# A change to a kernel

A Trainium2 kernel in Tile for eight cores. Each change is traced through the code before it is run; then its result is given, and at the end why.

## The inputs

From the reference program:

~~~python
kernel_name = 'mk_adaln_d2_jaxref_r8_4d25de'
~~~

The reference program's inputs, by name, type and shape, before any split over the cores:

~~~text
L0_attn_x: bfloat16 [4, 1024, 128]
L0_attn_Wq: bfloat16 [128, 128]
L0_attn_bq: bfloat16 [128]
L0_attn_Wk: bfloat16 [128, 128]
L0_attn_bk: bfloat16 [128]
L0_attn_Wv: bfloat16 [128, 128]
L0_attn_bv: bfloat16 [128]
L0_attn_Wo: bfloat16 [128, 128]
L0_attn_bo: bfloat16 [128]
L0_attn_alpha: bfloat16 [16, 5]
L0_attn_phi: bfloat16 [16, 5]
L0_attn_temperature: bfloat16 [1]
L0_attn_gamma: bfloat16 [128]
L0_attn_beta: bfloat16 [128]
L0_ffn_Wg: bfloat16 [128, 16]
L0_ffn_bg: bfloat16 [16]
L0_ffn_W1: bfloat16 [16, 128, 512]
L0_ffn_b1: bfloat16 [16, 512]
L0_ffn_W2: bfloat16 [16, 512, 128]
L0_ffn_b2: bfloat16 [16, 128]
L0_c: bfloat16 [4, 128]
L0_wmod: bfloat16 [128, 768]
L1_attn_wq: bfloat16 [16, 64, 128]
L1_attn_wk: bfloat16 [16, 64, 128]
L1_attn_wv: bfloat16 [16, 64, 128]
L1_attn_wo: bfloat16 [128, 1024]
L1_ffn_router_weight: bfloat16 [128, 8]
L1_ffn_gate_up_proj: bfloat16 [8, 128, 256]
L1_ffn_gate_up_proj_bias: bfloat16 [8, 256]
L1_ffn_down_proj: bfloat16 [8, 128, 128]
L1_ffn_down_proj_bias: bfloat16 [8, 128]
L1_c: bfloat16 [4, 128]
L1_wmod: bfloat16 [128, 768]
~~~

## The kernel

This version passes the check below. Parts that the changes do not touch are left out, as marked.

~~~python
import numpy as np
import concourse.bass as bass
import concourse.tile as tile
from concourse import mybir
dt = mybir.dt
ALU = mybir.AluOpType
AF = mybir.ActivationFunctionType
AX = mybir.AxisListType
F32, BF, F16, I32, I16 = dt.float32, dt.bfloat16, dt.float16, dt.int32, dt.int16
NSLOT = 4
FREQS = [31.0, 37.0, 41.0, 43.0, 47.0]
NF = len(FREQS)
TURN = 65536.0
SIN_SCALE = float(np.float32(2.0 * np.pi / TURN * (1.0 - 2.0 ** -22)))
# ... lines 15 to 24 left out
def _tables():
    order = lambda r, t: (r // 2) * 8 + BLK[r % 2][t]
    sel = np.zeros((8, 4, 8, 4), np.float32)
    pb = np.zeros((8, 4), np.float32)
# ... lines 29 to 38 left out
def _consts():
    k = np.arange(128)
    ident = np.eye(128, dtype=np.float32)
# ... lines 42 to 45 left out
def kernel(tc, ins, outs):
    nc = tc.nc
    out = outs[0]
    V, S, P, T = nc.vector, nc.scalar, nc.gpsimd, nc.tensor
# ... lines 50 to 52 left out
    half = pid % 2
    ctx = []
    def enter(cm):
        v = cm.__enter__()
        ctx.append(cm)
        return v
    def leave():
        ctx.pop().__exit__(None, None, None)
    keep = enter(tc.sbuf_pool(name="keep", bufs=1))
    def ktile(shape, dtype, name):
        return keep.tile(shape, dtype, name=name)
    con = ktile([128, 144], F32, "con")
    ident = con[:, 0:128]
    hmask = con[:, 128:144]
    ident_b = ktile([128, 128], BF, "ident_b")
    ident_h = ktile([128, 128], F16, "ident_h")
    ust_b = ktile([128, 128], BF, "ust_b")
    caus_b = ktile([128, 128], BF, "caus_b")
    ones_b = ktile([128, 128], BF, "ones_b")
    frac_b = ktile([128, 128], BF, "frac_b")
    ones_f = ktile([128, 128], F32, "ones_f")
    mhalf = ktile([128, 8], F32, "mhalf")
    ctab = ktile([128, 136], F32, "ctab")
    x1 = ktile([128, 4, 128], F32, "x1")
    x2 = ktile([128, 4, 128], F32, "x2")
    acc = ktile([128, 4, 128], F32, "acc")
    h2T = ktile([128, 512], BF, "h2T")
    modc = ktile([128, 2, 4], F32, "modc")
    modr = ktile([128, 4, 128], F32, "modr")
    onehot = ktile([128, 4, 128], BF, "onehot")
    onehot_f = ktile([128, 4, 16], F32, "onehot_f")
    logit = ktile([128, 4, 16], F32, "logit")
    lmax = ktile([128, 4], F32, "lmax")
    pre = ktile([128, 4, 16], F32, "pre")
    cntm = ktile([128, 4, 16], BF, "cntm")
    every_c = ktile([128, 8, 64], BF, "every_c")
    A = ktile([128, 16, 128], F16, "A")
    wvT = ktile([128, 1024], BF, "wvT")
    woT = ktile([128, 8, 128], BF, "woT")
    def rsqrt(dst, src, eps, n):
        V.tensor_scalar(dst, src, eps, None, ALU.add)
        P.tensor_tensor(dst, dst, mhalf[:, 0:n], ALU.pow)
    def ln_rows(pool, src, n, outdt, name):
        st = pool.tile([128, n, 6], F32, name=name + "st")
        mv = pool.tile([128, n, 2], F32, name=name + "mv")
        for b in range(n):
            V.bn_stats(st[:, b, :], src[b])
            V.bn_aggr(mv[:, b, :], st[:, b, :])
        rs = pool.tile([128, n], F32, name=name + "rs")
        rsqrt(rs[:], mv[:, :, 1], 1e-5, n)
        xn = pool.tile([128, n, 128], outdt, name=name + "xn")
        for b in range(n):
            V.tensor_scalar(xn[:, b, :], src[b], mv[:, b, 0:1], rs[:, b:b + 1], ALU.subtract, ALU.mult)
        return xn
    l0 = enter(tc.sbuf_pool(name="l0", bufs=1))
    def ltile(shape, dtype, name):
        return l0.tile(shape, dtype, name=name)
    kT = ltile([128, 1024], F16, "kT")
    qs = ltile([128, 512], F16, "qs")
    vaug = ltile([128, 8, 16, 9], F16, "vaug")
    woT0 = ltile([128, 128], BF, "woT0")
    bob = ltile([128, 128], BF, "bob")
    pcol = ltile([128, 16, NF], F32, "pcol")
    acol = ltile([128, 80], F32, "acol")
    diag = ltile([128, 80, 128], BF, "diag")
    ones_h = ltile([128, 128], F16, "ones_h")
    wg_f = ltile([128, 16], F32, "wg_f")
    bg_f = ltile([128, 16], F32, "bg_f")
# ... lines 121 to 164 stand in the diff
    nc.sync.dma_start(out=wg_b[:, 16:32], in_=ins["L0_ffn_bg"][:].partition_broadcast(128))
    rq = g0.tile([128, 8, 128], BF, name="rq")
    rk = g0.tile([128, 8, 128], BF, name="rk")
    rv = g0.tile([128, 8, 128], BF, name="rv")
    ro = g0.tile([128, 1024], BF, name="ro")
# ... lines 170 to 176 stand in the diff
    V.tensor_copy(ident_h[:], ident)
    hT = g0.tile([128, 8, 128], F16, name="hT")
# ... lines 179 to 202 stand in the diff
        V.tensor_copy(mrs[:], mr[:, 0:256])
        V.tensor_scalar(sg[:], mrs[:], 0.0, 2.0, ALU.is_ge, ALU.mult)
        V.scalar_tensor_tensor(mra[:], mrs[:], -1.0, mrs[:], ALU.mult, ALU.max)
# ... lines 206 to 266 stand in the diff
        V.memset(ones_f[:], 1.0)
        V.memset(onehot[:], 0.0)
        V.tensor_copy(wg_f[:], wg_b[:, 0:16])
        V.tensor_copy(bg_f[:], wg_b[:, 16:32])
    def bg_res():
        V.tensor_tensor(GB0[:], modr[:, 0, :], gb_b[:, 0, :], ALU.mult)
        BB0 = g0.tile([128, 128], F32, name="BB0")
        V.tensor_tensor(BB0[:], modr[:, 0, :], gb_b[:, 1, :], ALU.mult)
        V.tensor_tensor(x1[:], xt[:, 0:4, :], BB0[:].unsqueeze(1).to_broadcast([128, 4, 128]), ALU.add)
    def bg_A(j):
        ap_ = ps_m.tile([128, 4, 128], F32, name="ap_", tag="m")
        for i in range(4):
            h = 8 * (j // 2) + 2 * i + j % 2
            p0 = 64 * (h % 2)
            T.matmul(ap_[:, i, :], rq[p0:p0 + 64, h // 2, :], rk[p0:p0 + 64, h // 2, :], start=True, stop=True)
        V.tensor_copy(A[:, 8 * (j // 2) + j % 2:8 * (j // 2) + 8:2, :], ap_[:])
    def bg_T(dst, src, i):
        tp_ = ps_m.tile([128, 4, 128], BF, name="tp_", tag="m")
        for j in range(4):
# ... lines 286 to 292 stand in the diff
    W = {}
# ... lines 294 to 300 stand in the diff
            V.reciprocal(den[:], den[:])
            o = pool.tile([128, n, 128], F16, name="o")
# ... lines 303 to 386 stand in the diff
        hp_ = 2 // n
        for h in range(0, 16, hp_):
# ... lines 389 to 402 stand in the diff
            i = p * len(hs) // 4
            k0 = p * npc - i * 8
            for c in range(npc):
# ... lines 406 to 417 stand in the diff
        gi, s0, n, hs = units[u]
        zp = live[u]["z"]
        w = 2048 // len(hs)
        for j in range(k):
            f = f0 + j
            for p in range(4):
                h = hs[512 * p // w]
                T.matmul(zp[:, 512 * p:512 * p + 512], diag[:, h * NF + f, :], sn[:, j, 512 * p:512 * p + 512], start=(f == 0), stop=(f == NF - 1))
    def sins(u, part):
# ... lines 427 to 433 stand in the diff
            S.activation(sn[:].rearrange("p f n -> p (f n)"), low(d["pb"], 2), AF.Sin, scale=SIN_SCALE)
            d["snb"] = sn
    avs = {}
    def av_init(gi):
        s0, n = groups[gi]
        av = ps_v.tile([128, 144 * n], F32, name="av", tag="av")
        for q in range(n):
            for kc in range(8):
                T.matmul(av[:, 144 * q:144 * q + 144], ones_h[:], vaug[:, kc].rearrange("p h d -> p (h d)"),
                         start=(q == 0 and kc == 0), stop=False, skip_group_check=True)
        avs[gi] = av
    def tanh(u):
        th = att.tile([128, 2048], F16, name="th", bufs=1)
        S.activation(th[:], live[u]["z"][:], AF.Tanh, scale=0.5)
        live[u]["th"] = th
    def avmm(u):
        gi, s0, n, hs = units[u]
        if gi not in avs:
            av_init(gi)
        av = avs[gi]
        th = live[u]["th"]
        nq = 128 * n
        for i, h in enumerate(hs):
            for q in range(n):
                for kc in range(8):
                    c0 = 1024 * i + nq * kc + 128 * q
                    T.matmul(av[:, 144 * q + 9 * h:144 * q + 9 * h + 9], th[:, c0:c0 + 128], vaug[:, kc, h, :],
                             start=False, stop=(h == 15 and kc == 7), skip_group_check=True)
        del live[u]
    def mk_diag(h):
        for f in range(NF):
# ... lines 465 to 550 stand in the diff
    every_h = l1.tile([128, 8, 512], F16, name="every_h")
    gup = l1.tile([128, 8, 256], BF, name="gup")
    dpw = l1.tile([128, 8, 128], BF, name="dpw")
    gubr = l1.tile([8, 256], BF, name="gubr")
    dbp = l1.tile([128, 128], BF, name="dbp")
    rw_b = l1.tile([128, 8], BF, name="rw_b")
    rw_f = l1.tile([128, 8], F32, name="rw_f")
    gbc = l1.tile([128, 2, 8], F32, name="gbc")
    qa = l1.tile([128, 16, 512], F16, name="qa")
    va = l1.tile([128, 8, 16, 65], F16, name="va")
    vam = l1.tile([128, 4, 16, 65], F16, name="vam")
    un = l1.tile([128, 4, 1024], F16, name="un")
    uT = l1.tile([128, 8, 512], F16, name="uT")
    den = l1.tile([128, 2, 16, 4], F32, name="den")
    x3 = l1.tile([128, 4, 128], F32, name="x3")
    wpad = l1.tile([128, 4, 128], F16, name="wpad")
    P.memset(va[:, :, :, 64:65], 1.0)
    P.memset(dbp[:], 0.0)
    P.memset(wpad[:], 0.0)
    nc.scalar.dma_start(out=gup[:], in_=ins["L1_ffn_gate_up_proj"].rearrange("e d f -> d e f"))
    nc.scalar.dma_start(out=dpw[:], in_=ins["L1_ffn_down_proj"].rearrange("e i d -> i e d"))
    nc.scalar.dma_start(out=gubr[:], in_=ins["L1_ffn_gate_up_proj_bias"][:, :])
    nc.scalar.dma_start(out=dbp[0:8, :], in_=ins["L1_ffn_down_proj_bias"][:, :])
    nc.scalar.dma_start(out=rw_b[:], in_=ins["L1_ffn_router_weight"][:, :])
    with tc.sbuf_pool(name="fm", bufs=1) as fm, tc.psum_pool(name="fmp", bufs=6) as fmp:
        gate = fm.tile([128, 4], F32, name="gate")
        ex = fm.tile([128, 4, 16], F32, name="ex")
        V.tensor_tensor(ex[:], logit[:], lmax[:].unsqueeze(2).to_broadcast([128, 4, 16]), ALU.subtract)
        S.activation(ex[:], ex[:], AF.Exp)
        V.tensor_reduce(gate[:], ex[:], AX.X, ALU.add)
        V.reciprocal(gate[:], gate[:])
# ... lines 582 to 590 stand in the diff
        V.tensor_reduce(pos[:], base[:], AX.X, ALU.add)
        V.scalar_tensor_tensor(gate[:], pos[:], 256.0, gate[:], ALU.is_lt, ALU.mult)
        for t in range(4):
            V.scalar_tensor_tensor(acc[:, t, :], acc[:, t, :], gate[:, t:t + 1], modr[:, 1, :], ALU.mult, ALU.mult)
        V.tensor_tensor(x2[:], x1[:], acc[:], ALU.add)
        xn = ln_rows(fm, [x2[:, t, :] for t in range(4)], 4, F16, "l1")
        tp = fmp.tile([128, 4, 128], F16, name="tp1", tag="m")
        for t in range(4):
            T.transpose(tp[:, t, :], xn[:, t, :], ident_h[:])
        V.tensor_scalar(h1T[:], tp[:].rearrange("p b t -> p (b t)"), modc[:, 1, 1:2], modc[:, 1, 0:1], ALU.mult, ALU.add)
        with tc.collective(replica_groups=GROUPS, shared_outs=[every_h[:]], sems=1) as cc:
            (recv,) = cc.sems
            cc.remote_dma_broadcast_einops(every_h[:], h1T[:], remote_sem=recv, repeat="R p f -> S p R f")
            cc.wait_inc(recv, 16, acquire=[every_h[:]])
        nc.sync.dma_start(out=h1P[:], in_=every_h[:, bass.ds(nc.s_assert_within(pid + 1 - 2 * half, 0, 7), 1), :].rearrange("p o f -> p (o f)"))
        keys = [h1T, h1P]
        flip = [0]
        def evac(dst, src):
            flip[0] += 1
            (S.copy if flip[0] % 2 else V.tensor_copy)(dst, src)
        for h in range(16):
            qp = fmp.tile([128, 512], F32, name="qp1", tag="m")
            T.matmul(qp[:], A[:, h, :], h1T[:], start=True, stop=True)
            evac(qa[:, h, :], qp[:])
        V.tensor_copy(rw_f[:], rw_b[:])
        gtp = fmp.tile([128, 2, 8], BF, name="gtp", tag="m")
        for i in range(2):
            T.transpose(gtp[:, i, :], gubr[:, i::2], ident_b[0:8, 0:8])
        V.tensor_copy(gbc[:, 0, :], gtp[:, 0, :])
        V.tensor_scalar(gbc[:, 1, :], gtp[:, 1, :], 1.0, None, ALU.add)
        for w in range(2):
            for j in range(2):
                for t in range(4):
                    vp = fmp.tile([128, 512], F32, name="vp1", tag="m")
                    T.matmul(vp[:], keys[w][:, 128 * t:128 * t + 128], wvT[:, 512 * j:512 * j + 512], start=True, stop=True)
                    evac(va[:, 4 * w + t, 8 * j:8 * j + 8, 0:64], vp[:].rearrange("p (h e) -> p h e", e=64))
                    if w == 1:
                        V.tensor_scalar(vam[:, t, 8 * j:8 * j + 8, :], va[:, 4 + t, 8 * j:8 * j + 8, :], ctab[:, 132 + t:133 + t], None, ALU.mult)
    PA = [(0, 0, 0), (0, 1, 512), (0, 3, 896), (0, 2, 1024), (1, 2, 1280)]
    PB = [(1, 0, 0), (1, 1, 512), (1, 3, 896)]
    with tc.sbuf_pool(name="l1a", bufs=2) as l1a, tc.psum_pool(name="l1sa", bufs=1) as l1sa, \
            tc.psum_pool(name="l1u", bufs=2) as l1u, tc.psum_pool(name="l1t", bufs=1) as l1t:
        st1 = {}
        def scores(h, part):
            w_ = 1536 if part == 0 else 1024
            sp = l1sa.tile([128, w_], F32, name=f"s{part}")
            for (w, t, c) in (PA, PB)[part]:
                n = 512 - 128 * t
                T.matmul(sp[:, c:c + n], keys[w][:, 128 * t:128 * t + 128], qa[:, h, 128 * t:512], start=True, stop=True, skip_group_check=True)
            pt = l1a.tile([128, w_], BF, name=f"p{part}")
            S.activation(pt[:], sp[:], AF.Exp, scale=0.125)
            if part == 0:
                dv = pt[:].rearrange("p (a b) -> p a b", b=512)[:, :, 0:128]
                P.affine_select(out=dv, in_=dv, pattern=[[0, 3], [1, 128]], compare_op=ALU.is_ge, fill=0.0, base=0, channel_multiplier=-1)
                dv = pt[:, 896:1024]
                P.affine_select(out=dv, in_=dv, pattern=[[1, 128]], compare_op=ALU.is_ge, fill=0.0, base=0, channel_multiplier=-1)
# ... lines 647 to 662 left out
        def untr(c, pool):
            tp = pool.tile([128, 4, 128], F16, name="ut")
# ... lines 665 to 685 left out
    with tc.sbuf_pool(name="ck", bufs=1) as ck, tc.psum_pool(name="ckp", bufs=2) as ckp:
# ... lines 687 to 697 left out
    with tc.If(flag < 1):
        with tc.sbuf_pool(name="sl", bufs=2) as sl, tc.psum_pool(name="slp", bufs=1) as slp, tc.psum_pool(name="slm", bufs=1) as slm:
            pbm = sl.tile([128, 4, 128], BF, name="pbm", bufs=1)
            V.tensor_copy(pbm[:], ctab[:, 128:132].unsqueeze(2).to_broadcast([128, 4, 128]))
            for h in range(16):
                for t in range(4):
# ... lines 704 to 714 left out
                    for w in range(2):
                        for b in range(t + 1):
                            tp = slm.tile([128, 128], F16, name="ts")
# ... lines 718 to 727 left out
    with tc.sbuf_pool(name="ff", bufs=2) as ff, tc.sbuf_pool(name="ff1", bufs=1) as ff1, tc.psum_pool(name="ffp", bufs=7) as ffp, \
            tc.psum_pool(name="ffd", bufs=1) as ffd:
        xn = ln_rows(ff1, [x3[:, t, :] for t in range(4)], 4, F32, "f1")
        tp = ffp.tile([128, 4, 128], F32, name="tp3", tag="m")
# ... lines 732 to 737 left out
        lp = ffp.tile([128, 4, 8], F32, name="lp3", tag="m")
# ... lines 739 to 792 left out
        with tc.collective(replica_groups=GROUPS, shared_outs=[every_o[:]], sems=1) as cc:
            (recv,) = cc.sems
            cc.remote_dma_broadcast_einops(every_o[:], fin[:].rearrange("p t d -> p (t d)"), remote_sem=recv, repeat="R p f -> S p R f")
            cc.wait_inc(recv, 16, acquire=[every_o[:]])
        ov = out.rearrange("b (u s p) d -> p b u s d", u=2, s=4)
        ev = every_o[:].rearrange("p (b w) (u o d) -> p b w u o d", w=2, u=2, o=2)
# ... lines 799 to 804 left out
~~~

## The check

Each version is built for the chip and then run in the instruction-level simulator with its race detector on. The run must end, and the outputs must be finite and agree with the reference within bounds. A version can fail by a data race, a semaphore race, a deadlock, NaN or inf, wrong values, a read of memory that it has not written, or a refusal by the build. The simulator fills memory that was never written with NaN and refuses most reads of bytes that still belong to an earlier tile. Tile gives a tile its slot at its first write; tiles of one tag take their slots in the order in which the code first writes them, while other ready work may be reordered; a deadlock over slots is found when the kernel is built. The race detector takes semaphore waits and drains, with what follows from them, as order. Queue order serves between TensorE's matmuls and transposes, except in the row-tile case below; on another engine it does not order a compute instruction's write after an earlier compute instruction's read, whatever the distance. It also counts as data races, when nothing orders them, two engines on one PSUM bank and 32-partition quadrant, reads included; two matmuls from different row tiles of one tiling mode into one bank and quadrant; and two Pool instructions in which different Q7 cores both read or both write the same 16 partitions, the cores being counted from each operand's start partition. A wait on an engine's compute instruction covers its earlier compute instructions. Most reads of SBUF or PSUM bytes last written under another tensor's name are refused, padding included.

## Change 1, to the kernel above

~~~diff
--- before.py
+++ after.py
@@ -121,44 +121,49 @@
     GB0 = ltile([128, 128], F32, "GB0")
     hm = ltile([128, 16], F32, "hm")
     att = enter(tc.sbuf_pool(name="att", bufs=1))
-    ps_z = enter(tc.psum_pool(name="ps_z", bufs=1))
-    ps_s = enter(tc.psum_pool(name="ps_s", bufs=2))
-    ps_v = enter(tc.psum_pool(name="ps_v", bufs=1))
-    ps_m = enter(tc.psum_pool(name="ps_m", bufs=1))
+    pcx = []
+    def penter(cm):
+        pcx.append(cm)
+        return cm.__enter__()
+    ps_m = penter(tc.psum_pool(name="ps_m", bufs=1))
+    ps_v = penter(tc.psum_pool(name="ps_v", bufs=1))
+    ps_s = penter(tc.psum_pool(name="ps_s", bufs=2))
+    ps_z = penter(tc.psum_pool(name="ps_z", bufs=1))
     g0 = enter(tc.sbuf_pool(name="g0", bufs=1))
+    P.memset(mhalf[:], -0.5)
     x = ins["L0_attn_x"]
     xt = g0.tile([128, 8, 128], BF, name="xt")
-    own = [half, 3 - half, 4 + half, 7 - half]
-    par = [1 - half, 2 + half, 5 - half, 6 + half]
     cc_t = g0.tile([128, 2], BF, name="cc_t")
     nc.scalar.dma_start(out=cc_t[:, 0:1], in_=ins["L0_c"].rearrange("a d -> d a"))
     wmod = [g0.tile([128, 768], BF, name=f"wmod{i}") for i in range(2)]
     nc.scalar.dma_start(out=wmod[0][:], in_=ins["L0_wmod"][:, :])
     nc.gpsimd.dma_start(out=con[:], in_=cons[:, 0:144])
     wqkvo = g0.tile([128, 4, 128], BF, name="wqkvo")
-    for i, n in enumerate(("Wq", "Wk", "Wv", "Wo")):
+    xv = x[0].rearrange("(u s p) d -> p u s d", u=2, s=4)
+    xd = xt[:].rearrange("p (w u o) d -> p w u o d", w=2, u=2)
+    for w, o, blk in ((0, 0, half), (0, 1, 3 - half), (1, 0, 1 - half), (1, 1, 2 + half)):
+        nc.sync.dma_start(out=xd[:, w, :, o, :], in_=xv[:, :, bass.ds(blk, 1), :].rearrange("p u s d -> p u (s d)"))
+    for i, n in ((0, "Wq"), (1, "Wk")):
         nc.gpsimd.dma_start(out=wqkvo[:, i, :], in_=ins["L0_attn_" + n][:, :])
-    for t in range(4):
-        nc.sync.dma_start(out=xt[:, t, :], in_=x[0, bass.ds(own[t] * 128, 128), :])
-    for t in range(4):
-        nc.sync.dma_start(out=xt[:, 4 + t, :], in_=x[0, bass.ds(par[t] * 128, 128), :])
     bcol_b = g0.tile([128, 2], BF, name="bcol_b")
     for i, n in enumerate(("bq", "bk")):
         nc.scalar.dma_start(out=bcol_b[:, i:i + 1], in_=ins["L0_attn_" + n][:].unsqueeze(1))
     apb = g0.tile([128, 161], BF, name="apb")
-    nc.scalar.dma_start(out=apb[:, 80:160], in_=ins["L0_attn_phi"].rearrange("h f -> (h f)").partition_broadcast(128))
-    nc.scalar.dma_start(out=apb[:, 160:161], in_=ins["L0_attn_temperature"][:].partition_broadcast(128))
+    nc.gpsimd.dma_start(out=apb[:, 160:161], in_=ins["L0_attn_temperature"][:].partition_broadcast(128))
+    nc.gpsimd.dma_start(out=apb[:, 80:160], in_=ins["L0_attn_phi"].rearrange("h f -> (h f)").partition_broadcast(128))
     nc.gpsimd.dma_start(out=apb[:, 0:80], in_=ins["L0_attn_alpha"].rearrange("h f -> (h f)").partition_broadcast(128))
+    nc.sync.dma_start(out=cc_t[:, 1:2], in_=ins["L1_c"].rearrange("a d -> d a"))
+    nc.sync.dma_start(out=wmod[1][:], in_=ins["L1_wmod"][:, :])
+    for i, n in ((2, "Wv"), (3, "Wo")):
+        nc.sync.dma_start(out=wqkvo[:, i, :], in_=ins["L0_attn_" + n][:, :])
     bvb = g0.tile([128, 128], BF, name="bvb")
-    nc.gpsimd.dma_start(out=bvb[:], in_=ins["L0_attn_bv"][:].partition_broadcast(128))
+    nc.sync.dma_start(out=bvb[:], in_=ins["L0_attn_bv"][:].partition_broadcast(128))
     cmat = g0.tile([128, 256], F32, name="cmat")
     nc.sync.dma_start(out=cmat[:], in_=cons[:, 144:400])
     nc.sync.dma_start(out=bob[:], in_=ins["L0_attn_bo"][:].partition_broadcast(128))
     gb_b = g0.tile([128, 2, 128], BF, name="gb_b")
     nc.sync.dma_start(out=gb_b[:, 0, :], in_=ins["L0_attn_gamma"][:].partition_broadcast(128))
     nc.sync.dma_start(out=gb_b[:, 1, :], in_=ins["L0_attn_beta"][:].partition_broadcast(128))
-    nc.sync.dma_start(out=cc_t[:, 1:2], in_=ins["L1_c"].rearrange("a d -> d a"))
-    nc.sync.dma_start(out=wmod[1][:], in_=ins["L1_wmod"][:, :])
     nc.sync.dma_start(out=ctab[:], in_=tabs[bass.ds(pid, 1), :].rearrange("o f -> (o f)").partition_broadcast(128))
     wg_b = g0.tile([128, 32], BF, name="wg_b")
     nc.sync.dma_start(out=wg_b[:, 0:16], in_=ins["L0_ffn_Wg"][:, :])
@@ -170,7 +175,8 @@
     for t_, n in ((rq, "wq"), (rk, "wk"), (rv, "wv")):
         nc.sync.dma_start(out=t_[:], in_=ins["L1_attn_" + n].rearrange("(a two) e d -> (two e) a d", two=2))
     nc.sync.dma_start(out=ro[:], in_=ins["L1_attn_wo"][:, :])
-    P.memset(mhalf[:], -0.5)
+    manual = tc.manual_schedule(engines={mybir.EngineType.PE, mybir.EngineType.DVE, mybir.EngineType.Activation})
+    manual.__enter__()
     P.memset(ones_h[:], 1.0)
     P.memset(vaug[:, :, :, 8:9], 1.0)
     V.tensor_copy(ident_b[:], ident)
@@ -179,24 +185,27 @@
     sc = g0.tile([128, 2], F32, name="sc")
     sch = g0.tile([128, 2, 2], BF, name="sch")
     sch32 = g0.tile([128, 2], F32, name="sch32")
-    def mod_cols(l):
+    def mod_silu(l):
         S.activation(sc[:, l:l + 1], cc_t[:, l:l + 1], AF.Silu)
+    def mod_split(l):
         V.tensor_copy(sch[:, 0, l:l + 1], sc[:, l:l + 1])
         V.tensor_copy(sch32[:, l:l + 1], sch[:, 0, l:l + 1])
         V.tensor_tensor(sch[:, 1, l:l + 1], sc[:, l:l + 1], sch32[:, l:l + 1], ALU.subtract)
+    def mod_mm(l):
         mp = ps_m.tile([128, 512], F32, name="mp", tag="m")
         for j, i in enumerate((0, 1, 3, 4)):
             for k in range(2):
                 T.matmul(mp[:, j:j + 1], wmod[l][:, 128 * i:128 * i + 128], sch[:, k, l:l + 1], start=(k == 0), stop=(k == 1))
         V.tensor_copy(modc[:, l, :], mp[:, 0:4])
         V.tensor_scalar(modc[:, l, 1::2], modc[:, l, 1::2], 1.0, None, ALU.add)
+    reps = [g0.tile([128, 2, 128], BF, name=f"rep{l}") for l in range(2)]
+    def mod_rep(l):
+        V.tensor_copy(reps[l][:], sch[:, :, l:l + 1].to_broadcast([128, 2, 128]))
     def mod_rows(l):
-        rep = g0.tile([128, 2, 128], BF, name="rep")
-        V.tensor_copy(rep[:], sch[:, :, l:l + 1].to_broadcast([128, 2, 128]))
         mr = ps_m.tile([128, 512], F32, name="mr", tag="m")
         for j, i in enumerate((2, 5)):
             for k in range(2):
-                T.matmul(mr[:, 128 * j:128 * j + 128], rep[:, k, :], wmod[l][:, 128 * i:128 * i + 128], start=(k == 0), stop=(k == 1))
+                T.matmul(mr[:, 128 * j:128 * j + 128], reps[l][:, k, :], wmod[l][:, 128 * i:128 * i + 128], start=(k == 0), stop=(k == 1))
         sg = g0.tile([128, 256], F32, name="sg")
         mrs = g0.tile([128, 256], F32, name="mrs")
         mra = g0.tile([128, 256], F32, name="mra")
@@ -206,61 +215,80 @@
         V.tensor_scalar(mra[:], mra[:], 0.25, None, ALU.max)
         V.scalar_tensor_tensor(modr[:, 2 * l:2 * l + 2, :].rearrange("p a d -> p (a d)"), sg[:], -1.0, mra[:], ALU.add, ALU.mult)
     with tc.sbuf_pool(name="pro", bufs=1) as pro:
-        mod_cols(0)
         st = pro.tile([128, 8, 6], F32, name="st")
         mv = pro.tile([128, 8, 2], F32, name="mv")
         rs = pro.tile([128, 8], F32, name="rs")
         xn = pro.tile([128, 8, 128], F16, name="xn")
-        wt = pro.tile([128, 4, 128], BF, name="wt")
-        wp = ps_z.tile([128, 4, 128], BF, name="wp", tag="z")
-        for i in range(4):
+        wt = pro.tile([128, 2, 128], BF, name="wt")
+        bcol = pro.tile([128, 2], F32, name="bcol")
+        tmp = pro.tile([128, 2], F32, name="tmp")
+        def stats(j, o):
+            for b in (4 * j + o, 4 * j + 2 + o):
+                V.bn_stats(st[:, b, :], xt[:, b, :])
+            for b in (4 * j + o, 4 * j + 2 + o):
+                V.bn_aggr(mv[:, b, :], st[:, b, :])
+        def norm(j):
+            for b in range(4 * j, 4 * j + 4):
+                V.tensor_scalar(xn[:, b, :], xt[:, b, :], mv[:, b, 0:1], rs[:, b:b + 1], ALU.subtract, ALU.mult)
+            tp = ps_s.tile([128, 4, 128], F16, name="tp", tag="s")
+            for b in range(4):
+                T.transpose(tp[:, b, :], xn[:, 4 * j + b, :], ident_h[:])
+            return tp
+        def hmod(j, tp):
+            V.tensor_scalar(hT[:, 4 * j:4 * j + 4, :], tp[:], modc[:, 0, 1:2], modc[:, 0, 0:1], ALU.mult, ALU.add)
+            return hT[:, 4 * j:4 * j + 4, :].rearrange("p b t -> p (b t)")
+        wp = ps_z.tile([128, 2, 128], BF, name="wp", tag="z")
+        for i in range(2):
             T.transpose(wp[:, i, :], wqkvo[:, i, :], ident_b[:])
+        mod_silu(0)
         S.copy(wt[:], wp[:])
-        bcol = pro.tile([128, 2], F32, name="bcol")
-        V.tensor_copy(bcol[:], bcol_b[:])
-        tmp = pro.tile([128, 2], F32, name="tmp")
+        stats(0, 0)
+        mod_split(0)
+        stats(0, 1)
+        rsqrt(rs[:, 0:4], mv[:, 0:4, 1], 1e-5, 4)
+        stats(1, 0)
+        mod_mm(0)
+        stats(1, 1)
+        rsqrt(rs[:, 4:8], mv[:, 4:8, 1], 1e-5, 4)
         V.tensor_copy(tmp[:, 0:1], apb[:, 160:161])
         V.scalar_tensor_tensor(tmp[:, 1:2], tmp[:, 0:1], -1.0, tmp[:, 0:1], ALU.mult, ALU.max)
         V.tensor_scalar(tmp[:, 1:2], tmp[:, 1:2], 0.1, float(np.sqrt(8.0)), ALU.add, ALU.mult)
         V.reciprocal(tmp[:, 1:2], tmp[:, 1:2])
         V.tensor_scalar(hm[:], hmask, tmp[:, 1:2], None, ALU.mult)
+        V.tensor_copy(bcol[:], bcol_b[:])
+        tp0 = norm(0)
+        tp1 = norm(1)
+        h0 = hmod(0, tp0)
+        qp = ps_s.tile([128, 512], F32, name="qp", tag="s")
+        T.matmul(qp[:], wt[:, 0, :], h0, start=True, stop=True)
+        h1 = hmod(1, tp1)
+        kp0 = ps_m.tile([128, 512], F32, name="kp", tag="m")
+        T.matmul(kp0[:], wt[:, 1, :], h0, start=True, stop=True)
+        V.tensor_scalar(qs[:], qp[:], bcol[:, 0:1], None, ALU.add)
+        S.activation(kT[:, 0:512], kp0[:], AF.Identity, bias=bcol[:, 1:2])
+        kp1 = ps_z.tile([128, 512], F32, name="kp1", tag="z")
+        T.matmul(kp1[:], wt[:, 1, :], h1, start=True, stop=True)
+        S.activation(kT[:, 512:1024], kp1[:], AF.Identity, bias=bcol[:, 1:2])
+        mod_silu(1)
         ap2 = apb[:, 80:160].rearrange("p (h f) -> p h f", f=NF)
-        ptmp = pro.tile([128, 16], F32, name="ptmp")
         V.tensor_scalar(pcol[:], ap2, float(TURN / (2.0 * np.pi)), None, ALU.mult)
         for f in range(1, NF):
             V.scalar_tensor_tensor(pcol[:, :, f], pcol[:, :, 0], -float(FREQS[0] / FREQS[f]), pcol[:, :, f], ALU.mult, ALU.add)
-        for j in range(2):
-            for b in range(4 * j, 4 * j + 4):
-                V.bn_stats(st[:, b, :], xt[:, b, :])
-                V.bn_aggr(mv[:, b, :], st[:, b, :])
-            rsqrt(rs[:, 4 * j:4 * j + 4], mv[:, 4 * j:4 * j + 4, 1], 1e-5, 4)
-            for b in range(4 * j, 4 * j + 4):
-                V.tensor_scalar(xn[:, b, :], xt[:, b, :], mv[:, b, 0:1], rs[:, b:b + 1], ALU.subtract, ALU.mult)
-            tp = ps_s.tile([128, 4, 128], F16, name="tp", tag="s")
-            for b in range(4):
-                T.transpose(tp[:, b, :], xn[:, 4 * j + b, :], ident_h[:])
-            V.tensor_scalar(hT[:, 4 * j:4 * j + 4, :], tp[:], modc[:, 0, 1:2], modc[:, 0, 0:1], ALU.mult, ALU.add)
-            hj = hT[:, 4 * j:4 * j + 4, :].rearrange("p b t -> p (b t)")
-            if j == 0:
-                qp = ps_s.tile([128, 512], F32, name="qp", tag="s")
-                T.matmul(qp[:], wt[:, 0, :], hj, start=True, stop=True)
-                V.tensor_scalar(qs[:], qp[:], bcol[:, 0:1], None, ALU.add)
-            kp = ps_m.tile([128, 512], F32, name="kp", tag="m")
-            T.matmul(kp[:], wt[:, 1, :], hj, start=True, stop=True)
-            S.activation(kT[:, 512 * j:512 * j + 512], kp[:], AF.Identity, bias=bcol[:, 1:2])
-        def vproj(j):
-            vp = ps_m.tile([128, 4, 128], F32, name="vp", tag="m")
-            for b in range(4):
-                T.matmul(vp[:, b, :], hT[:, 4 * j + b, :], wt2[:, 0, :], start=True, stop=True)
-            for b in range(4):
-                V.tensor_tensor(vaug[:, 4 * j + b, :, 0:8], vp[:, b, :].rearrange("p (h d) -> p h d", d=8),
-                                bvb[:].rearrange("p (h d) -> p h d", d=8), ALU.add)
-        wt2 = g0.tile([128, 1, 128], BF, name="wt2")
-        V.tensor_copy(wt2[:, 0, :], wt[:, 2, :])
-        V.tensor_copy(woT0[:], wt[:, 3, :])
-        V.tensor_copy(acol[:], apb[:, 0:80])
+    wt2 = g0.tile([128, 128], BF, name="wt2")
+    def bg_wvo():
+        wp_ = ps_m.tile([128, 2, 128], BF, name="wp_", tag="m")
+        for i in range(2):
+            T.transpose(wp_[:, i, :], wqkvo[:, 2 + i, :], ident_b[:])
+        V.tensor_copy(wt2[:], wp_[:, 0, :])
+        V.tensor_copy(woT0[:], wp_[:, 1, :])
+    def vproj(j):
+        vp = ps_m.tile([128, 4, 128], F32, name="vp", tag="m")
+        for b in range(4):
+            T.matmul(vp[:, b, :], hT[:, 4 * j + b, :], wt2[:], start=True, stop=True)
+        for b in range(4):
+            V.tensor_tensor(vaug[:, 4 * j + b, :, 0:8], vp[:, b, :].rearrange("p (h d) -> p h d", d=8),
+                            bvb[:].rearrange("p (h d) -> p h d", d=8), ALU.add)
     def bg_consts():
-        V.tensor_copy(ust_b[:], cmat[:, 0:128])
         V.tensor_copy(caus_b[:], cmat[:, 128:256])
         V.memset(ones_b[:], 1.0)
         V.memset(frac_b[:], 1.0 / 128.0)
@@ -286,7 +314,11 @@
             T.transpose(tp_[:, j, :], src(4 * i + j), ident_b[:])
         V.tensor_copy(dst[:, 512 * i:512 * i + 512], tp_[:].rearrange("p a b -> p (a b)"))
     woTf = woT[:].rearrange("p a b -> p (a b)")
-    bg0 = [bg_consts, lambda: mod_cols(1), lambda: mod_rows(0), lambda: mod_rows(1), bg_res]
+    def bg_split():
+        V.tensor_copy(ust_b[:], cmat[:, 0:128])
+        mod_split(1)
+        mod_rep(0)
+    bg0 = [bg_wvo, lambda: vproj(0), lambda: vproj(1), bg_split, bg_consts, lambda: mod_mm(1), lambda: (mod_rows(0), mod_rep(1)), lambda: mod_rows(1), bg_res]
     bg0 += [lambda j=j: bg_A(j) for j in range(4)]
     bg0 += [lambda i=i: bg_T(wvT, lambda k: rv[:, k, :], i) for i in range(2)]
     bg0 += [lambda i=i: bg_T(woTf, lambda k: ro[:, 128 * k:128 * k + 128], i) for i in range(2)]
@@ -294,7 +326,7 @@
     def post(s0, n, av, pool, pm):
         st_ = {}
         sl = slice(s0, s0 + n)
-        def p1():
+        def pa():
             den = pool.tile([128, n, 16], F32, name="den")
             avv = av[:].rearrange("p (q h d) -> p q h d", q=n, h=16)
             V.tensor_scalar(den[:], avv[:, :, :, 8], 2e-10, None, ALU.add)
@@ -303,84 +335,108 @@
             for q in range(n):
                 V.tensor_tensor(o[:, q, :].rearrange("p (h d) -> p h d", d=8), avv[:, q, :, 0:8], den[:, q, :].unsqueeze(2).to_broadcast([128, 16, 8]), ALU.mult)
             st_["o"] = o
-        def p2():
+        def pb():
             op = pm([128, n, 128], F16, "op")
             for q in range(n):
                 T.transpose(op[:, q, :], st_["o"][:, q, :], ident_h[:])
-            oT = pool.tile([128, n, 128], F16, name="oT")
-            V.tensor_copy(oT[:], op[:])
-            wo = pm([128, n, 128], F32, "wo")
-            for q in range(n):
-                T.matmul(wo[:, q, :], oT[:, q, :], woT0[:], start=True, stop=False)
-                T.matmul(wo[:, q, :], frac_b[:], bob[:], start=False, stop=True)
-            xn = ln_rows(pool, [wo[:, q, :] for q in range(n)], n, F32, "pa")
+            st_["oT"] = pool.tile([128, n, 128], F16, name="oT")
+            V.tensor_copy(st_["oT"][:], op[:])
+        def stat(src, nm):
+            st = pool.tile([128, n, 6], F32, name=nm + "st")
+            mv = pool.tile([128, n, 2], F32, name=nm + "mv")
+            for q in range(n):
+                V.bn_stats(st[:, q, :], src(q))
+            for q in range(n):
+                V.bn_aggr(mv[:, q, :], st[:, q, :])
+            rs = pool.tile([128, n], F32, name=nm + "rs")
+            rsqrt(rs[:], mv[:, :, 1], 1e-5, n)
+            st_[nm] = (mv, rs)
+        def norm(src, nm):
+            mv, rs = st_[nm]
+            xn = pool.tile([128, n, 128], F32, name=nm + "xn")
+            for q in range(n):
+                V.tensor_scalar(xn[:, q, :], src(q), mv[:, q, 0:1], rs[:, q:q + 1], ALU.subtract, ALU.mult)
+            return xn
+        def pc():
+            st_["wo"] = pm([128, n, 128], F32, "wo")
+            for q in range(n):
+                T.matmul(st_["wo"][:, q, :], st_["oT"][:, q, :], woT0[:], start=True, stop=False)
+                T.matmul(st_["wo"][:, q, :], frac_b[:], bob[:], start=False, stop=True)
+            stat(lambda q: st_["wo"][:, q, :], "pa")
+        def pd():
+            xn = norm(lambda q: st_["wo"][:, q, :], "pa")
             V.tensor_tensor(xn[:], xn[:], GB0[:].unsqueeze(1).to_broadcast([128, n, 128]), ALU.mult)
             V.tensor_tensor(x1[:, sl, :], xn[:], x1[:, sl, :], ALU.add)
-        def p3():
-            xm = ln_rows(pool, [x1[:, s0 + q, :] for q in range(n)], n, F32, "pb")
+            stat(lambda q: x1[:, s0 + q, :], "pb")
+        def pe():
+            st_["xm"] = norm(lambda q: x1[:, s0 + q, :], "pb")
+        def pf():
             mp = pm([128, n, 128], F32, "mp2")
             for q in range(n):
-                T.transpose(mp[:, q, :], xm[:, q, :], ident)
+                T.transpose(mp[:, q, :], st_["xm"][:, q, :], ident)
             h2f = pool.tile([128, n, 128], F32, name="h2f")
             V.tensor_scalar(h2f[:], mp[:], modc[:, 0, 3:4], modc[:, 0, 2:3], ALU.mult, ALU.add)
             V.tensor_copy(h2T[:, 128 * s0:128 * (s0 + n)], h2f[:].rearrange("p q t -> p (q t)"))
+            st_["h2f"] = h2f
+        def pg():
             lp = pm([128, n, 16], F32, "lp")
             for q in range(n):
-                T.matmul(lp[:, q, :], h2f[:, q, :], wg_f[:], start=True, stop=True)
+                T.matmul(lp[:, q, :], st_["h2f"][:, q, :], wg_f[:], start=True, stop=True)
             V.tensor_tensor(logit[:, sl, :], lp[:], bg_f[:].unsqueeze(1).to_broadcast([128, n, 16]), ALU.add)
             V.tensor_reduce(lmax[:, sl], logit[:, sl, :], AX.X, ALU.max)
-            for q in range(n):
-                s = s0 + q
-                V.tensor_scalar(onehot_f[:, s, :], logit[:, s, :], lmax[:, s:s + 1], None, ALU.is_ge)
+            V.tensor_tensor(onehot_f[:, sl, :], logit[:, sl, :], lmax[:, sl].unsqueeze(2).to_broadcast([128, n, 16]), ALU.is_ge)
             V.tensor_copy(onehot[:, sl, 0:16], onehot_f[:, sl, :])
-        def p4():
-            cp = pm([128, 2, n, 16], F32, "cp")
-            for q in range(n):
-                T.matmul(cp[:, 0, q, :], ones_b[:], onehot[:, s0 + q, 0:16], start=True, stop=True)
-                T.matmul(cp[:, 1, q, :], ust_b[:], onehot[:, s0 + q, 0:16], start=True, stop=True)
-            V.tensor_copy(cntm[:, sl, :], cp[:, 0])
-            V.tensor_copy(pre[:, sl, :], cp[:, 1])
-        return [p1, p2, p3, p4]
-    def moe(s, pool, pm, act):
+        def ph():
+            cp = pm([128, 512], F32, "cp")
+            for q in range(n):
+                T.matmul(cp[:, 16 * q:16 * q + 16], ones_b[:], onehot[:, s0 + q, 0:16], start=True, stop=True)
+                T.matmul(cp[:, 32 + 16 * q:48 + 16 * q], ust_b[:], onehot[:, s0 + q, 0:16], start=True, stop=True)
+                T.matmul(cp[:, 128 + 128 * q:256 + 128 * q], onehot[:, s0 + q, :], ident_b[:], start=True, stop=True)
+            V.tensor_copy(cntm[:, sl, :].rearrange("p q e -> p (q e)"), cp[:, 0:16 * n])
+            V.tensor_copy(W["ohT"][:, sl, :].rearrange("p q e -> p (q e)"), cp[:, 128:128 + 128 * n])
+            V.tensor_copy(pre[:, sl, :].rearrange("p q e -> p (q e)"), cp[:, 32:32 + 16 * n])
+        return [pa, pb, pc, pd, pe, pf, pg, ph]
+    def moe_mask(s, r, hmk, pm):
+        mk = pm([128, 4, 128], F32, "mk")
+        for j in range(4):
+            e = 4 * r + j
+            T.matmul(mk[:, j, :], onehot[:, s, e:e + 1].to_broadcast([128, 128]), ident_b[:], start=True, stop=True)
+        V.tensor_tensor(hmk[:, 4 * r:4 * r + 4, :], mk[:], h2T[:, 128 * s:128 * s + 128].unsqueeze(1).to_broadcast([128, 4, 128]), ALU.mult)
+    def moe_hid(s, H, hmk, lo, hi):
+        for e in range(lo, hi):
+            for c in range(4):
+                T.matmul(H[:, c, :], W["w1"][:, e, 128 * c:128 * c + 128], hmk[:, e, :], start=(e == 0 and c == 0), stop=False, skip_group_check=True)
+        if hi == 16:
+            for c in range(4):
+                T.matmul(H[:, c, :], W["b1p"][:, 128 * c:128 * c + 128], W["ohT"][:, s, :], start=False, stop=(c == 3), skip_group_check=True)
+    def moe_y(s, r, hid, pm):
+        yp = pm([128, 4, 128], F32, "yp")
+        for k in range(4):
+            T.matmul(yp[:], hid[:, k, :], W["w2"][:, 4 * r:4 * r + 4, k, :], start=(k == 0), stop=False)
+        T.matmul(yp[:], W["ohT"][:, s, :], W["b2p"][:].unsqueeze(1).to_broadcast([128, 4, 128]), start=False, stop=True)
+        return yp
+    def moe(s, pool, pm):
         st_ = {}
-        w1, w2, b1p, b2p = W["w1"], W["w2"], W["b1p"], W["b2p"]
         def mA(r):
             if r == 0:
                 st_["hm"] = pool.tile([128, 16, 128], BF, name="hmk")
-                ot = pm([128, 128], BF, "ot")
-                T.transpose(ot[:], onehot[:, s, :], ident_b[:])
-                st_["ohT"] = pool.tile([128, 128], BF, name="ohT")
-                V.tensor_copy(st_["ohT"][:], ot[:])
-            mk = pm([128, 4, 128], F32, "mk")
-            for j in range(4):
-                e = 4 * r + j
-                T.matmul(mk[:, j, :], onehot[:, s, e:e + 1].to_broadcast([128, 128]), ident_b[:], start=True, stop=True)
-            V.tensor_tensor(st_["hm"][:, 4 * r:4 * r + 4, :], mk[:], h2T[:, 128 * s:128 * s + 128].unsqueeze(1).to_broadcast([128, 4, 128]), ALU.mult)
+            moe_mask(s, r, st_["hm"], pm)
         def mH(r):
             if r == 0:
                 st_["H"] = pm([128, 4, 128], F32, "H")
-            H = st_["H"]
-            for j in range(4):
-                e = 4 * r + j
-                for c in range(4):
-                    T.matmul(H[:, c, :], w1[:, e, 128 * c:128 * c + 128], st_["hm"][:, e, :], start=(e == 0 and c == 0), stop=False, skip_group_check=True)
-            if r == 3:
-                for c in range(4):
-                    T.matmul(H[:, c, :], b1p[:, 128 * c:128 * c + 128], st_["ohT"][:], start=False, stop=(c == 3), skip_group_check=True)
+            moe_hid(s, st_["H"], st_["hm"], 8 * r, 8 * r + 8)
+            if r == 1:
                 st_["hid"] = pool.tile([128, 4, 128], BF, name="hid")
-                V.tensor_scalar(st_["hid"][:], H[:], 0.0, None, ALU.max)
+                V.tensor_scalar(st_["hid"][:], st_["H"][:], 0.0, None, ALU.max)
         def mY(r):
-            yp = pm([128, 4, 128], F32, "yp")
-            for k in range(4):
-                T.matmul(yp[:], st_["hid"][:, k, :], w2[:, 4 * r:4 * r + 4, k, :], start=(k == 0), stop=False)
-            T.matmul(yp[:], st_["ohT"][:], b2p[:].unsqueeze(1).to_broadcast([128, 4, 128]), start=False, stop=True)
+            yp = moe_y(s, r, st_["hid"], pm)
             for j in range(4):
                 e = 4 * r + j
                 if e == 0:
                     V.tensor_scalar(acc[:, s, :], yp[:, j, :], onehot_f[:, s, e:e + 1], None, ALU.mult)
                 else:
                     V.scalar_tensor_tensor(acc[:, s, :], yp[:, j, :], onehot_f[:, s, e:e + 1], acc[:, s, :], ALU.mult, ALU.add)
-        return [lambda f=f, r=r: f(r) for f in (mA, mH, mY) for r in range(4)]
+        return [lambda f=f, r=r: f(r) for f, k in ((mA, 4), (mH, 2), (mY, 4)) for r in range(k)]
     groups = [(0, 2), (2, 1), (3, 1)]
     units = []
     for gi, (s0, n) in enumerate(groups):
@@ -389,14 +445,13 @@
             units.append((gi, s0, n, list(range(h, h + hp_))))
     NU = len(units)
     live = {}
-    def front(u):
+    def front0(u):
         gi, s0, n, hs = units[u]
         nq = 128 * n
         qm = att.tile([128, 256], F16, name="qm", bufs=2)
         for i, h in enumerate(hs):
             V.tensor_scalar(qm[:, nq * i:nq * i + nq], qs[:, 128 * s0:128 * s0 + nq], hm[:, h:h + 1], None, ALU.mult)
         pa = att.tile([128, 3, 2048], I32, name="pha", bufs=2)
-        pb_ = att.tile([128, 2, 2048], I32, name="phb", bufs=1)
         npc = 512 // nq
         for p in range(4):
             sp = ps_s.tile([128, 512], F32, name="sp", tag="s")
@@ -406,12 +461,17 @@
                 kc = k0 + c
                 T.matmul(sp[:, nq * c:nq * c + nq], kT[:, 128 * kc:128 * kc + 128], qm[:, nq * i:nq * i + nq], start=True, stop=True)
             V.tensor_scalar(pa[:, 0, 512 * p:512 * p + 512], sp[:], float(TURN / FREQS[0]), pcol[:, hs[i], 0:1], ALU.mult, ALU.add)
+        live[u] = dict(pa=pa)
+    def frontf(u, f):
+        gi, s0, n, hs = units[u]
+        d = live[u]
+        if f == 3:
+            d["pb"] = att.tile([128, 2, 2048], I32, name="phb", bufs=1)
+        pa = d["pa"]
         w = 2048 // len(hs)
-        for f in range(1, NF):
-            dst = pa[:, f, :] if f < 3 else pb_[:, f - 3, :]
-            for i, h in enumerate(hs):
-                V.tensor_scalar(dst[:, w * i:w * i + w], pa[:, 0, w * i:w * i + w], float(FREQS[0] / FREQS[f]), pcol[:, h, f:f + 1], ALU.mult, ALU.add)
-        live[u] = dict(pa=pa, pb=pb_)
+        dst = pa[:, f, :] if f < 3 else d["pb"][:, f - 3, :]
+        for i, h in enumerate(hs):
+            V.tensor_scalar(dst[:, w * i:w * i + w], pa[:, 0, w * i:w * i + w], float(FREQS[0] / FREQS[f]), pcol[:, h, f:f + 1], ALU.mult, ALU.add)
     def low(ph, k):
         return ph[:].rearrange("p f n -> p (f n)").bitcast(I16).rearrange("p (n two) -> p n two", two=2)[:, 0:2048 * k, 0]
     def zmm(u, sn, f0, k):
@@ -427,7 +487,12 @@
         d = live[u]
         if part == 0:
             sn = att.tile([128, 3, 2048], F16, name="sna", bufs=2)
-            S.activation(sn[:].rearrange("p f n -> p (f n)"), low(d["pa"], 3), AF.Sin, scale=SIN_SCALE)
+            if u == 0:
+                l3 = low(d["pa"], 3)
+                for f in range(3):
+                    S.activation(sn[:, f, :], l3[:, 2048 * f:2048 * f + 2048], AF.Sin, scale=SIN_SCALE)
+            else:
+                S.activation(sn[:].rearrange("p f n -> p (f n)"), low(d["pa"], 3), AF.Sin, scale=SIN_SCALE)
             d["sna"] = sn
         else:
             sn = att.tile([128, 2, 2048], F16, name="snb", bufs=1)
@@ -465,86 +530,114 @@
             i = h * NF + f
             V.tensor_scalar(diag[:, i, :], ident_b[:], acol[:, i:i + 1], None, ALU.mult)
     bgq = list(bg0)
-    g0_open = True
     mid = None
     def pm_mid(shape, dtype, name):
         return ps_m.tile(shape, dtype, name=name, tag="m")
-    def end_group(gi):
+    def end_group(gi, pm):
         s0, n = groups[gi]
-        return post(s0, n, avs[gi], mid, pm_mid)
-    front(0)
+        return post(s0, n, avs[gi], mid, pm)
+    def open_mid():
+        leave()
+        m = enter(tc.sbuf_pool(name="mid", bufs=1))
+        W["w1"] = m.tile([128, 16, 512], BF, name="w1")
+        W["w2"] = m.tile([128, 16, 4, 128], BF, name="w2")
+        W["b1p"] = m.tile([128, 512], BF, name="b1p")
+        W["b2p"] = m.tile([128, 128], BF, name="b2p")
+        W["ohT"] = m.tile([128, 4, 128], BF, name="ohT")
+        P.memset(W["b1p"][:], 0.0)
+        P.memset(W["b2p"][:], 0.0)
+        nc.sync.dma_start(out=W["b1p"][0:16, :], in_=ins["L0_ffn_b1"][:, :])
+        nc.sync.dma_start(out=W["b2p"][0:16, :], in_=ins["L0_ffn_b2"][:, :])
+        for q in range(4):
+            nc.sync.dma_start(out=W["w1"][:, 4 * q:4 * q + 4, :], in_=ins["L0_ffn_W1"][4 * q:4 * q + 4].rearrange("e d h -> d e h"))
+        for q in range(4):
+            nc.sync.dma_start(out=W["w2"][:, 4 * q:4 * q + 4], in_=ins["L0_ffn_W2"][4 * q:4 * q + 4].rearrange("e (c p) d -> p e c d", p=128))
+        return m
+    def bg(k=1):
+        for _ in range(k):
+            if bgq:
+                bgq.pop(0)()
+    front0(0)
+    frontf(0, 1)
+    frontf(0, 2)
+    V.tensor_copy(acol[:], apb[:, 0:80])
     for u in range(NU):
         gi, s0, n, hs = units[u]
-        if gi == 0:
-            for h in hs:
-                mk_diag(h)
         sins(u, 0)
+        if u > 0:
+            zmm(u - 1, live[u - 1]["snb"], 3, 2)
+        frontf(u, 3)
+        frontf(u, 4)
+        if gi > 0:
+            if u == 17:
+                mid = open_mid()
+            if u in (17, 25):
+                pg_ = gi - 1
+                pieces = end_group(pg_, pm_mid)
+                bgq = pieces[:1] + bgq + pieces[1:]
+                for s in range(groups[pg_][0], groups[pg_][0] + groups[pg_][1]):
+                    bgq += moe(s, mid, pm_mid)
+        bg()
+        if u == 0:
+            mk_diag(0)
         if u + 1 < NU:
-            front(u + 1)
+            front0(u + 1)
         if u > 0:
             tanh(u - 1)
+        if gi > 0 or u == 0:
+            bg(2 if len(bgq) > 3 * (NU - u) else 1)
+        if u + 1 < NU:
+            frontf(u + 1, 1)
+            frontf(u + 1, 2)
+            if units[u + 1][0] == 0:
+                for h in units[u + 1][3]:
+                    mk_diag(h)
+        if gi > 0 or u == 0:
+            bg()
         live[u]["z"] = ps_z.tile([128, 2048], F32, name="zp", tag="z")
         zmm(u, live[u]["sna"], 0, 3)
-        if u == 0:
-            vproj(0)
-            vproj(1)
-        else:
+        sins(u, 1)
+        if u > 0:
             avmm(u - 1)
-        sins(u, 1)
-        zmm(u, live[u]["snb"], 3, 2)
-        if gi == 0:
-            for _ in range(1):
-                if bgq:
-                    bgq.pop(0)()
-        else:
-            if units[u - 1][0] != gi:
-                if g0_open:
-                    assert not bgq
-                    leave()
-                    g0_open = False
-                    mid = enter(tc.sbuf_pool(name="mid", bufs=1))
-                    W["w1"] = mid.tile([128, 16, 512], BF, name="w1")
-                    W["w2"] = mid.tile([128, 16, 4, 128], BF, name="w2")
-                    W["b1p"] = mid.tile([128, 512], BF, name="b1p")
-                    W["b2p"] = mid.tile([128, 128], BF, name="b2p")
-                    P.memset(W["b1p"][:], 0.0)
-                    P.memset(W["b2p"][:], 0.0)
-                    nc.sync.dma_start(out=W["b1p"][0:16, :], in_=ins["L0_ffn_b1"][:, :])
-                    nc.sync.dma_start(out=W["b2p"][0:16, :], in_=ins["L0_ffn_b2"][:, :])
-                    for q in range(4):
-                        nc.sync.dma_start(out=W["w1"][:, 4 * q:4 * q + 4, :], in_=ins["L0_ffn_W1"][4 * q:4 * q + 4].rearrange("e d h -> d e h"))
-                    for q in range(4):
-                        nc.sync.dma_start(out=W["w2"][:, 4 * q:4 * q + 4], in_=ins["L0_ffn_W2"][4 * q:4 * q + 4].rearrange("e (c p) d -> p e c d", p=128))
-                ps0, pn = groups[gi - 1]
-                pieces = end_group(gi - 1)
-                bgq = pieces[:1] + bgq + pieces[1:]
-                for s in range(ps0, ps0 + pn):
-                    bgq += moe(s, mid, pm_mid, False)
-            left = NU - u
-            k = 3 if len(bgq) > 2 * left else 2
-            for _ in range(k):
-                if bgq:
-                    bgq.pop(0)()
+    zmm(NU - 1, live[NU - 1]["snb"], 3, 2)
     tanh(NU - 1)
+    bg(len(bgq))
     avmm(NU - 1)
-    while bgq:
-        bgq.pop(0)()
-    for f in end_group(2):
+    manual.__exit__(None, None, None)
+    tail_post = end_group(2, lambda sh, d_, nm: ps_t.tile(sh, d_, name=nm, tag="t"))
+    tail_post[0]()
+    pcx.pop().__exit__(None, None, None)
+    pcx.pop().__exit__(None, None, None)
+    ps_t = penter(tc.psum_pool(name="ps_t", bufs=5))
+    ps_a = penter(tc.psum_pool(name="ps_a", bufs=1))
+    for f in tail_post[1:]:
         f()
     with tc.collective(replica_groups=GROUPS, shared_outs=[every_c[:]], sems=1) as cc:
         (recv,) = cc.sems
         cc.remote_dma_broadcast_einops(every_c[:], cntm[:].rearrange("p t e -> p (t e)"), remote_sem=recv, repeat="R p f -> S p R f")
         cc.wait_inc(recv, 16, acquire=[every_c[:]])
-    def pm_tail(shape, dtype, name):
-        if name == "H":
-            return ps_z.tile(shape, dtype, name=name, tag="z")
-        return ps_s.tile(shape, dtype, name=name, tag="s")
-    for f in moe(3, mid, pm_tail, True):
-        f()
-    for _ in range(5):
+    def pm_t(shape, dtype, name):
+        return ps_t.tile(shape, dtype, name=name, tag="t")
+    hmk = mid.tile([128, 16, 128], BF, name="hmk")
+    H3 = pm_t([128, 4, 128], F32, "H")
+    for r in range(4):
+        moe_mask(3, r, hmk, pm_t)
+        moe_hid(3, H3, hmk, 4 * r, 4 * r + 4)
+    hid = mid.tile([128, 4, 128], BF, name="hid")
+    V.tensor_scalar(hid[:, 0:2, :], H3[:, 0:2, :], 0.0, None, ALU.max)
+    S.activation(hid[:, 2:4, :], H3[:, 2:4, :], AF.Relu)
+    ysel = mid.tile([128, 16, 128], F16, name="ysel")
+    ya = ps_a.tile([128, 128], F32, name="ya")
+    for r in range(4):
+        yp = moe_y(3, r, hid, pm_t)
+        V.tensor_tensor(ysel[:, 4 * r:4 * r + 4, :], yp[:], onehot_f[:, 3, 4 * r:4 * r + 4].unsqueeze(2).to_broadcast([128, 4, 128]), ALU.mult)
+        for j in range(4):
+            T.matmul(ya[:], ident_h[:], ysel[:, 4 * r + j, :], start=(r == 0 and j == 0), stop=(r == 3 and j == 3))
+    V.tensor_copy(acc[:, 3, :], ya[:])
+    while pcx:
+        pcx.pop().__exit__(None, None, None)
+    for _ in range(3):
         leave()
-    leave()
-    leave()
     l1 = enter(tc.sbuf_pool(name="l1", bufs=1))
     h1T = l1.tile([128, 512], F16, name="h1T")
     h1P = l1.tile([128, 512], F16, name="h1P")
@@ -582,9 +675,10 @@
         bt = fm.tile([128, 4, 16, 32], F32, name="bt")
         ev = every_c[:].rearrange("p r (t e) -> p e (r t)", t=4)
         for t in range(4):
-            V.tensor_tensor(bt[:, t], ev, ctab[:, 32 * t:32 * t + 32].unsqueeze(1).to_broadcast([128, 16, 32]), ALU.mult)
+            P.tensor_tensor(bt[:, t], ev, ctab[:, 32 * t:32 * t + 32].unsqueeze(1).to_broadcast([128, 16, 32]), ALU.mult)
         base = fm.tile([128, 4, 16], F32, name="base")
-        V.tensor_reduce(base[:], bt[:], AX.X, ALU.add)
+        for t in range(4):
+            V.tensor_reduce(base[:, t, :], bt[:, t], AX.X, ALU.add)
         V.tensor_tensor(base[:], base[:], pre[:], ALU.add)
         V.tensor_tensor(base[:], base[:], onehot_f[:], ALU.mult)
         pos = fm.tile([128, 4], F32, name="pos")
~~~

### Trace

1. The hunks in order.
 - PSUM pools move to their own stack `pcx`, in the order ps_m, ps_v, ps_s, ps_z. The `mhalf` memset moves up, and loads are regrouped, with xt in four DMAs.
 - `manual_schedule` covers PE, DVE and ACT.
 - The mod helpers are split; `reps` is new.
 - The prologue is reordered: `kp1` in ps_z, and `bg_wvo`/`vproj` as background work.
 - `post` has eight pieces, and ohT moves to `W["ohT"]`. `moe` is split, with mH in two halves.
 - `front` becomes `front0`/`frontf`, and Sin is in three parts for u=0.
 - The main loop is software-pipelined, with the tail on ps_t/ps_a and new tiles `ysel` and `ya`.
 - `bt` moves to Pool, and `base` is reduced per t.

2. xt order. View `p (w u o) d` gives index 4w+2u+o; source block is 4u+s. For w=0 this gives half, 3-half, 4+half, 7-half, which is the old `own`. For w=1 it gives 1-half, 2+half, 5-half, 6+half, the old `par`. The largest s is 3, within s=4, and all eight slices are written.

3. Prologue statistics. `stats(0,0)` covers blocks 0,2 and `stats(0,1)` covers 1,3 before `rsqrt(rs[:, 0:4]...)`; j=1 likewise covers 4 to 7. `mhalf` is set by Pool before the first pow.

4. Prologue PSUM. Could program order on PE block on a slot? ps_s has two: tp0, tp1, then `qp` needs tp0's, last read by `hmod(0, tp0)`, written earlier in the code. `kp0` takes ps_m after mp's reads in `mod_mm(0)`. `kp1` takes ps_z after `S.copy(wt[:], wp[:])`. Each release precedes the next first write, so no cycle. Banks: 1 + 1 (ps_v 1152 B) + 2 + 4 = 8.

5. Mod chain. `mod_silu(1)` runs in the prologue; `bg_split` does `mod_split(1)` and `mod_rep(0)`; then `mod_mm(1)`, `mod_rows(0)` with `mod_rep(1)`, `mod_rows(1)`. Each reader follows its writer, and ust_b is written in `bg_split` long before `ph`.

6. Is background work done before `open_mid` leaves g0? bg0 has 9+4+2+2 = 17 entries. Unit 0 pops three (17 is not above 96), namely bg_wvo and both vproj. Units 1 to 14 pop one each, so index 16 goes at u=14. `vaug` is complete before `avmm(0)` in iteration 1.

7. Main loop, first trips. Before the loop: front0(0), frontf(0,1), frontf(0,2), acol.
 - u=0: sins(0,0), frontf 3 and 4, `mk_diag(0)`, front0(1), frontf(1,1..2), mk_diag(1), zp0, `zmm(0, sna)`, sins(0,1).
 - u=1: `zmm(0, snb, 3, 2)` closes zp0, `tanh(0)` reads it, and only then is zp1 first written in the single ps_z slot; `avmm(0)` ends the trip.

 The single-slot tiles follow the same pattern. snb(1) is written after zmm(0) has read snb(0), phb(1) after sins(0,1), and th(1) after avmm(0). pha has two slots for u and u+1. `live[u-1]` is deleted only in avmm, after its last use. Diag for head h precedes its zmm.

8. Middle and last. Units: 16, 8, 8, so NU=32.
 - At u=17 avs[0] is complete, since avmm(15) ran at u=16. `pa` is popped first, by `bg()`, before `avmm(16)` calls `av_init(1)` on the sole ps_v slot. At u=25 `pieces[:1]` is again at the front, ahead of `avmm(24)`.
 - Queue: 8+20 = 28 entries, 24 popped over u=17..24, 4 left; plus 18 gives 22, 21 popped, and `bg(len(bgq))` takes the last.

 After u=31, zmm, tanh and avmm for unit 31 follow in that order.

9. Does ps_m with one slot stay held across a piece that asks for it? `wo` lives from pc to pd, H from mH(0) to mH(1); both pairs are adjacent in bgq. The only insertion ahead is `pa`, which takes no PSUM tile. No deadlock follows.

10. `cp` regions for n=2: 0:32, 32:64, 128:384, all inside 512 fp32. Each matmul starts and stops alone, so a later start clears only bits, not data, as the Trainium skill's PSUM page states. The reads cover exactly the written columns. ohT rows from 16 up are zero because `onehot` was memset, matching the zero rows of b1p and b2p.

11. SBUF at mid. keep: about 23616 B. l0: 27968. att: 49152+16384+24576+8192+4096+1024 = 103424. mid: 35072 for weights and ohT, then about 13700 for o, oT, norms, h2f, hmk, hid, ysel, giving about 48770. Total is about 203780 of about 212,800, so more than 9000 B stay free.

12. Tail pools. pcx pops ps_z and ps_s, freeing six banks; ps_t 5 plus ps_a 1 fit. `pa` for group 2 reads ps_v, which stays open. Final pops go ps_a, ps_t, ps_v, ps_m. ctx holds keep, l0, att, mid, and `leave()` three times leaves keep.

13. Do the halves of H3 collide? `V.tensor_scalar(hid[:, 0:2, :], H3[:, 0:2, :]...)` and `S.activation(hid[:, 2:4, :], H3[:, 2:4, :], AF.Relu)` read one 2 KiB bank from two engines, a real conflict if unordered. H3 is a single tile, and Tile orders any two engines on one bank of one tensor, disjoint columns or not. That pair is serialized, so no collision.

14. `ya`: 16 matmuls, start only at r=0, j=0, in its own bank; yp groups lie in other banks. Identity times ysel, summed in fp32, reproduces the masked sum. ysel F16 rounding is small. Slots: H3 holds one of five while mk and yp cycle through four, each evacuated by DVE.

15. Pool `bt`: SBUF operands only; all start at partition 0, so the cores keep their own partitions. ev's (r t) merges at step 16, as 64 = 4·16. every_c is acquired by the collective; the reduce of `bt[:, t]` follows under Tile. New DVE operations each take at most one PSUM input (`yp` with onehot_f, `mk` with h2T).

16. Row tiles: `bg_A` keeps p0 fixed within a bank, since h%2 equals j%2, and successive uses are separated by the DVE copy. `manual_schedule` is not defined in the printed lines, which leaves some doubt about its own checks.

17. No fault was found. The riskiest access is the split read of H3, closed by same-bank ordering inside one tile; next is the ps_v handover at u=17 and u=25, closed by `pieces[:1] + bgq`. The forecast is a pass.

Verdict before the run: it passes the check (chance of passing: 80 in 100).

### Result

The version passed the check.

## Why change 1 passed

A near version deadlocked:

~~~text
concourse.bass_interp.DeadlockException: Deadlock detected!
Tile av_2753 (needed by I-2754, InstMatmult from kernel.py::507) is waiting for a slot of tag 'av' (without tag= or offset=, a tile's tag is its name) of pool 'ps_v' (bufs=1); all of that tag's slots are held by av_1802.
If the tiles on a line above must be live at the same time, raise bufs= for their tag or give some of them another tag.
Core 0, ins I-2755, InstMatmult from kernel.py::507 deadlocked waiting for instruction I-2754, InstMatmult from kernel.py::507 to start in instruction I-2755
[cut]
~~~

From that version to this one:

~~~diff
--- before.py
+++ after.py
@@ -574,5 +574,6 @@
             if u in (17, 25):
                 pg_ = gi - 1
-                bgq += end_group(pg_, pm_mid)
+                pieces = end_group(pg_, pm_mid)
+                bgq = pieces[:1] + bgq + pieces[1:]
                 for s in range(groups[pg_][0], groups[pg_][0] + groups[pg_][1]):
                     bgq += moe(s, mid, pm_mid)
~~~

The weakest place is the single `ps_v` slot at `u == 25`. There, `avmm(24)` ends the trip by calling `av_init(2)`, which needs the slot that `avs[1]` holds until group 1's `pa` has read it.

The line `bgq = pieces[:1] + bgq + pieces[1:]` puts `pa` at the queue's front. The next `bg()` therefore writes it before `avmm(24)`. `avmm(23)` ran at `u == 24`, so the sums that `pa` reads are complete.

In the near version `bgq += end_group(pg_, pm_mid)` left `pa` behind four pieces, the `mY` pieces of `s == 1`. Three pops at `u == 25` do not reach it. The new `av` is then first written before `pa`. Under `manual_schedule`, PE likely stands at that matmul. The fourth `mY` needs PE matmuls written after it, and `pa` follows that `mY` on DVE, so the cycle closes.

The message says `av_2753` waits for tag `av` of `ps_v` (bufs=1), held by `av_1802`. It names no groups. Groups 2 and 1 are likely, because at `u == 17` the queue is empty and either line puts `pa` first.

The deciding rule comes from the code and the message: with one slot, the old tile's last reader must not stand behind work that needs the new tile's writer to proceed.

The trace in hindsight. The forecast was right. Step 8 decided it: 28 pieces less 24 pops leaves 4, plus 18 gives 22, and `pieces[:1]` goes in front of `avmm(24)`. These counts hold on recount.

Step 6 is false in one number: "17 is not above 96". `bg()` has already popped one piece when the test runs, so it compares 16. The three pops stand. Step 14 is loose about `yp`: the two writes of `hid` are the last reads of H3, so H3 no longer holds a slot through the `yp` tiles. This only leaves more slots free.

The pool totals of step 11 and the banks of steps 4 and 12 recount correctly. Step 16 left open what `manual_schedule` checks, since its definition is not printed. The result settles that build and simulator accept it here; it settles nothing about a chip run, which was not run.

To carry over. When background pieces are queued around a pipelined loop with program order kept on the engines, count the queue at each group change, leftovers included, and check that the last reader of a single-slot tile is popped before the next tile's first write.
